# A change to a kernel

A Trainium2 kernel in raw Bass. Each change is traced through the code before it is run; then its result is given, and at the end why.

## The inputs

The reference program's inputs, by name, type and shape:

~~~text
L0_attn_hidden_states: float32 [8, 512, 128]
L0_attn_norm_w: float32 [128]
L0_attn_in_proj_w: float32 [128, 5152]
L0_attn_conv_w: float32 [3072, 4]
L0_attn_conv_b: float32 [3072]
L0_attn_dt_bias: float32 [32]
L0_attn_A_log: float32 [32]
L0_attn_D: float32 [32]
L0_attn_gate_norm_w: float32 [2048]
L0_attn_out_proj_w: float32 [2048, 128]
L0_ffn_ln1_g: float32 [128]
L0_ffn_ln1_b: float32 [128]
L0_ffn_w1: float32 [512, 128]
L0_ffn_b1: float32 [512]
L0_ffn_ln2_g: float32 [512]
L0_ffn_ln2_b: float32 [512]
L0_ffn_w2: float32 [128, 512]
L0_ffn_b2: float32 [128]
~~~

## The kernel

This version passes the check below. Parts that the changes do not touch are left out, as marked.

~~~python
from contextlib import ExitStack
import numpy as np
import concourse.bass as bass
from concourse import mybir
F32 = mybir.dt.float32
F32R = mybir.dt.float32r
BF16 = mybir.dt.bfloat16
ALU = mybir.AluOpType
ACT = mybir.ActivationFunctionType
AX_X = mybir.AxisListType.X
P = 128
NB, S, DM = 8, 512, 128
H, HP, G, NS, KW = 32, 64, 8, 64, 4
DI = H * HP
CH = S // P
NCH = NB * CH
UNITS, R = G // 2, 4
SLOTS = UNITS * R
TILES = 10
CONVS = 6
HID = 512
HT = HID // P
# ... lines 23 to 25 left out
DPROJ = DT0 + H
PLAN = [[2], [3, 4], [1, 0], [5]]
TAPS = [[(2, 1), (2, 2), (2, 3)], [(3, 1), (3, 2), (4, 1), (3, 3), (4, 2), (4, 3)],
        [(1, 1), (0, 1), (1, 2), (1, 3), (0, 2), (0, 3)], [(5, 1), (5, 2), (5, 3)]]
CONV_ORDER = [(q, t) for q in range(UNITS) for r in range(R) for t in PLAN[r]]
NCONV = len(CONV_ORDER)
def tap_numbers():
    found, n = {}, 0
    for q in range(UNITS):
        for r in range(R):
            for t, shift in TAPS[r]:
                found[q, t, shift] = n
                n += 1
    return found
TAP = tap_numbers()
NTAP = len(TAP)
# ... lines 42 to 50 stand in the diff
XO_SLOT = LAG_OUT
def back(b, n, lag):
    m = n - lag
    while m < 0:
        b, m = b - 1, m + SLOTS
    if isinstance(b, int) and not 0 <= b < NB:
        return None
    return b, m
def following(b):
    return None if isinstance(b, int) and b + 1 >= NB else b + 1
def misc_plan():
    plan = []
    for q in range(UNITS):
        for r in range(R):
            n = 4 * q + r
            if r == 0:
# ... lines 67 to 81 left out
MISC = misc_plan()
# ... lines 83 to 95 left out
def build(nc, hid_in, norm_w, in_w, conv_w, conv_b, dt_bias, a_log, d_skip, gnorm_w, out_w,
          ln1_g, ln1_b, w1, b1, ln2_g, ln2_b, w2, b2, out):
    ctx = ExitStack()
    with ctx:
# ... lines 100 to 103 left out
        def sem(name):
            return ctx.enter_context(nc.semaphore(name))
# ... lines 106 to 113 left out
        w_out = sb("w_out", [P, SLOTS, DM])
# ... lines 115 to 123 left out
        w2x = sb("w2x", [P, HT, WCOL])
        fg1 = sb("fg1", [P, 1])
        fb1 = sb("fb1", [P, 2])
        b1p = sb("b1p", [P, HT])
        b1s = sb("b1s", [P, HT])
        b2row = sb("b2row", [P, DM])
        bias2 = sb("bias2", [P, DM])
        qdiag = sb("qdiag", [P, DM])
# ... lines 132 to 134 left out
        xn_dram = nc.dram_tensor("xn_scratch", (P, NCH, DM), F32, kind="Internal").ap()
        res_dram = nc.dram_tensor("residual_scratch", (P, NCH, DM), F32, kind="Internal").ap()
        x1_dram = nc.dram_tensor("x1_scratch", (P, NCH, DM), F32, kind="Internal").ap()
        xn_hi = sb("xn_hi", [P, 2, S], F32R)
        xn_lo = sb("xn_lo", [P, 2, S], F32R)
        xn_stage = sb("xn_stage", [P, CH, DM])
        r_stage = sb("r_stage", [P, CH, DM])
# ... lines 142 to 163 left out
        bank = [pb(f"bank{i}", [P, S]) for i in range(8)]
        proj_bank, bc_bank, misc_bank, y_bank, out_bank = bank[0:2], bank[2:4], bank[4:6], bank[6], bank[7]
        def x_bank(b):
            return bank[6] if b == 0 else bank[b % 2]
        def tile_bank(b, n, t):
            if isinstance(b, int) and b == 0 and n < R:
                return bank[FIRST_BANKS[CONV_ORDER.index((0, t))]]
# ... lines 171 to 177 left out
        xg = [t.rearrange("p (c d) -> p c d", d=DM) for t in quarter]
# ... lines 179 to 182 left out
        mean, var = mv_in[:, :, 0], mv_in[:, :, 1]
        var_eps, root, newton, r1, r2, r12, res_scale, res_bias = (stat[:, 256 + 32 * i:288 + 32 * i] for i in range(8))
        ones_p = stat[:, 512:640]
        da3 = work[:, 4096:5632].bitcast(BF16).rearrange("p (k b i) -> p k b i", k=3, b=NB)
        pr3 = raw_w[:, 2048:3584].bitcast(BF16).rearrange("p (k b i) -> p k b i", k=3, b=NB)
        xn_cm = (sq, rbs)
        w_dt = raw_w2[:, DT0 - 4096:DT0 - 4096 + H]
        prod = raw_w[:, 1024:2048]
        zeros = bt[:, 0, :]
        da_cols, pr_cols = (t[:, :].rearrange("p (c b i) -> p c b i", c=CH, b=NB) for t in (da_parts, pr_parts))
        w_loaded = [sem(f"w_loaded_{q}") for q in range(UNITS)]
        aux_loaded = sem("aux_loaded")
        w2_loaded = sem("w2_loaded")
        wo_loaded = sem("wo_loaded")
        small_loaded = sem("small_loaded")
        x_loaded = [sem(f"x_loaded_{i}") for i in range(4)]
# ... lines 199 to 204 stand in the diff
        wdt_done = sem("wdt_done")
        xn0_t = sem("xn0_t")
        in_stats = sem("in_stats")
        in_aggr = sem("in_aggr")
        rstep_v = sem("rstep_v")
        rstep_a = sem("rstep_a")
        xn_done = sem("xn_done")
        xn_t = sem("xn_t")
        xn_copied = sem("xn_copied")
        resid = sem("resid")
        w_norm = sem("w_norm")
        whi = sem("whi")
        wlo = sem("wlo")
        raw_parts = sem("raw_parts")
        raw_parts_v = sem("raw_parts_v")
        da_part = sem("da_part")
# ... lines 221 to 260 left out
        hstep = sem("hstep")
# ... lines 262 to 271 left out
        rbc_copied = sem("rbc_copied")
        normed = sem("normed")
        x1_done = sem("x1_done")
# ... lines 275 to 292 left out
        f_add = sem("f_add")
        f_mm2 = sem("f_mm2")
# ... lines 295 to 297 left out
        f_out = sem("f_out")
        f_stored = sem("f_stored")
# ... lines 300 to 324 left out
        def raw_t(i):
            return work[:, 1024 * i:1024 * i + 1024].rearrange("p (c d) -> p c d", d=DM)
        qw, qt = conv[:, 0:2, :], conv[:, 2:4, :]
        ones = xn_stage[:, 0, :]
        qs = xn_stage[:, 1, :]
        q_magic = qs[:, 40:41]
        free_h = w_hi[:, 0:UNITS - 1, :, :].rearrange("p q t d -> p (q t d)")
        fhi = [free_h[:, S * k:S * k + S] for k in (0, 1)]
        flo = [free_h[:, S * k:S * k + S] for k in (2, 3)]
        dt_flat = dt_all[:, :, :].rearrange("p c h -> p (c h)")
        homes = [chan[:, 1, :], chan[:, 2, :], dt_flat[:, 0:S], dt_flat[:, S:2 * S], cbs[:, 0, :], cbs[:, 1, :], gate[:, 0, :]]
        fx = [t.rearrange("p (c d) -> p c d", d=DM) for t in homes] + [r_stage[:, :, :]]
        fxn = [t.rearrange("p (c d) -> p c d", d=DM) for t in (chan[:, 5, :], xdt[:, 0, :])]
        g2row, b2beta = chan[:, 3, :], chan[:, 4, :]
        fsq = [[xdt[:, 1, :], xdt[:, 2, :]], [chan[:, 3, :]] * 2, [chan[:, 4, :]] * 2, [cdec[:, 0, :]] * 2]
        fge = lm[:, :, :, :].rearrange("p (k a) b s -> p k (a b) s", k=2)
        fst = xn_stage[:, 2:4, :].rearrange("p c d -> p (c d)")
        bn_x = fst[:, 0:6 * CH].rearrange("p (c k) -> p c k", k=6)
# ... lines 343 to 354 stand in the diff
                eng.wait_ge(s, value)
        def item(i):
            return 0 <= i < NB
        def tile_sources(q):
            found = []
            bsrc = raw_w2[:, P * q:P * q + P]
            csrc = raw_w2[:, G * NS + P * q:G * NS + P * q + P]
            found.append((0, (bsrc, lambda w: w[:, q, 0, :])))
            found.append((1, (csrc, lambda w: w[:, q, 1, :])))
            for t0, at in ((2, X0), (CONVS, Z0)):
                src = raw_w[:, at + 512 * q:at + 512 * q + 512].rearrange("p (a r d) -> p r a d", a=2, r=R)
                found.append((t0, (src, lambda w, t0=t0: w[:, q, t0:t0 + R, :].rearrange("p r (a d) -> p r a d", a=2))))
            return found
        NSMALL = 2 + 2 * UNITS * 2 + 4 + 4
        def conv_of(b, ci):
            return (sq, rbs)[ci - 4][:, :] if b == 0 and ci in (4, 5) else conv[:, ci % 4, :]
# ... lines 371 to 376 left out
        def _(sp):
# ... lines 378 to 385 left out
            with nc.allow_non_contiguous_dma(reason="small parameters"):
# ... lines 387 to 389 left out
                for a in range(2):
                    half = slice(HP * a, HP * a + HP)
                    for q in range(UNITS):
                        sp.dma_start(cw[half, q, 2:CONVS, :],
                                     conv_w[0:DI].rearrange("(q a r p) k -> q a p r k", q=UNITS, a=2, r=R)[q, a]).then_inc(small_loaded, 16)
                        sp.dma_start(cb_bias[half, q, 2:CONVS],
                                     conv_b[0:DI].rearrange("(q a r p) -> q a p r", q=UNITS, a=2, r=R)[q, a]).then_inc(small_loaded, 16)
                for t, at in ((0, DI), (1, DI + G * NS)):
                    sp.dma_start(cw[:, :, t, :], conv_w[at:at + G * NS].rearrange("(q p) k -> p q k", p=P)).then_inc(small_loaded, 16)
                    sp.dma_start(cb_bias[:, :, t], conv_b[at:at + G * NS].rearrange("(q p) -> p q", p=P)).then_inc(small_loaded, 16)
# ... lines 400 to 412 left out
            with nc.allow_non_contiguous_dma(reason="small parameters"):
                for a in range(2):
                    half = slice(HP * a, HP * a + HP)
                    for q in range(UNITS):
                        sp.dma_start(gnw[half, R * q:R * q + R],
                                     gnorm_w.rearrange("(q a r p) -> q a p r", q=UNITS, a=2, r=R)[q, a]).then_inc(aux_loaded, 16)
                        sp.dma_start(dskip[half, R * q:R * q + R],
# ... lines 420 to 441 left out
            def batch(b):
# ... lines 443 to 446 left out
                if not (isinstance(b, int) and b == 0):
                    sp.wait_ge(x1_done, b)
# ... lines 449 to 456 left out
            sp.dma_start(qw[:, 0, :].rearrange("p (t d) -> p t d", d=DM), w1.rearrange("(t p) d -> p t d", p=P)).then_inc(q_load, 16)
            sp.dma_start(qw[:, 1, :], w2).then_inc(q_load, 16)
            sp.dma_start(b2row[:, :], b2.rearrange("(o h) -> o h", o=1).broadcast_to([P, DM])).then_inc(b2_load, 16)
            def load(i):
                sp.dma_start(fx[i], x1_dram[:, CH * i:CH * i + CH, :]).then_inc(f_loaded[i], 16)
            sp.wait_ge(cdec_done, NB * SLOTS - R)
            sp.wait_ge(skipped, NB * SLOTS - 7)
            load(0)
            load(1)
            sp.wait_ge(skipped, NB * SLOTS - 6)
            sp.dma_start(g2row, ln2_g.rearrange("(o h) -> o h", o=1).broadcast_to([P, HID])).then_inc(rows_load, 16)
            sp.wait_ge(skipped, NB * SLOTS - 5)
            sp.dma_start(b2beta, ln2_b.rearrange("(o h) -> o h", o=1).broadcast_to([P, HID])).then_inc(rows_load, 16)
            sp.wait_ge(xdt_done, 2 * CH * NB * SLOTS)
            load(2)
            load(3)
            sp.wait_ge(m_done, NB * SLOTS)
            load(4)
# ... lines 475 to 484 stand in the diff
            gp.memset(neghalf[:, :], -0.5).then_inc(consts, 1)
            gp.memset(eps_c[:, :], EPS).then_inc(consts, 1)
            gp.memset(zeros, 0.0).then_inc(consts, 1)
            gp.memset(blockones[:, :], 0.0).then_inc(consts, 1)
            gp.wait_ge(consts, 5)
            i4 = ident4[:, :].rearrange("p (c i) -> p c i", c=CH)
            gp.affine_select(out=i4, in_=i4, compare_op=ALU.not_equal, fill=1.0, base=0,
                             pattern=[[0, CH], [-1, P]], channel_multiplier=1).then_inc(ident_done, 1)
            gp.wait_ge(ident_done, 1)
            for a in range(2):
                gp.memset(blockones[HP * a:HP * a + HP, a:a + 1], 1.0).then_inc(consts, 1)
                gp.wait_ge(consts, 6 + a)
            gp.memset(sel[:, :, :], 0.0).then_inc(consts, 1)
            gp.wait_ge(consts, 8)
            def select_rows(k, q):
                part = sel[32 * k:32 * k + 32, :, :].rearrange("k (q r) (a c) -> k q r a c", r=R, a=2)
# ... lines 501 to 517 left out
            def slot(b, n):
# ... lines 519 to 528 left out
                def normalise():
                    if back(b, n, LAG_NORM) is None:
                        return
                    bb, m = back(b, n, LAG_NORM)
                    if b == NB and m >= LATE_M:
                        return
                    v = m // R
                    after(gp, rbc_copied, UNITS, bb, v)
                    after(gp, sq_done, SLOTS, bb, m)
                    gp.tensor_tensor(gated[:, v % 2, m % R, :], gated[:, v % 2, m % R, :], rbs[:, :], ALU.mult).then_inc(normed, 1)
                def decay_product():
                    if back(b, n, LAG_M) is None:
                        return
                    bb, m = back(b, n, LAG_M)
                    mq, mr = divmod(m, R)
                    after(gp, cb_copied, 2 * UNITS, bb, 2 * mq + 1)
                    after(gp, xw_done, NXW * SLOTS, bb, NXW * (m + 1) - 1)
                    gp.tensor_tensor(lm[:, mr, :, :], lm[:, mr, :, :], cbs[:, :, :], ALU.mult).then_inc(m_done, 1)
                def square_sum():
                    if yy is None or yy[1] % R == 0:
                        return
                    bb, m = yy
                    after(gp, sq_done, SLOTS, bb, m)
                    after(gp, ssum_step, 3 * UNITS, bb, 3 * (m // R) + m % R - 2)
                    gp.tensor_tensor(ssum[:, m // R % 2, :], ssum[:, m // R % 2, :], sq[:, :], ALU.add).then_inc(ssum_step, 1)
                def root():
                    if back(b, n, LAG_VAR) is None:
                        return
                    bb, m = back(b, n, LAG_VAR)
                    v = m // R
                    after(gp, var_copied, UNITS, bb, v)
                    after(gp, rexp_done, UNITS, bb, v - 1)
# ... lines 561 to 568 stand in the diff
                    square_sum()
                    decay_product()
                else:
                    normalise()
                    decay_product()
                    square_sum()
            def row_root(i):
                if not item(i):
                    return
                gp.wait_ge(f_xaggr, CH * i + CH)
                gp.tensor_tensor(ve_x, mv_x[:, :, 1], eps_c[:, 0:CH], ALU.add).then_inc(f_xeps, 1)
                gp.wait_ge(f_xeps, i + 1)
                reach(gp, f_xn, CH * i)
                gp.tensor_tensor(r_x, ve_x, neghalf[:, 0:CH], ALU.pow).then_inc(f_xr, 1)
            def hidden_root(i):
                if not item(i):
                    return
                gp.wait_ge(f_y, 2 * i + 2)
                reach(gp, f_out, CH * i)
                gp.tensor_tensor(r_h, ve_h, neghalf[:, 0:CH], ALU.pow).then_inc(f_hr, 1)
            def add_bias(i):
# ... lines 590 to 593 left out
                gp.tensor_tensor(fx[i], fx[i], bias2[:, :].unsqueeze(1).broadcast_to([P, CH, DM]), ALU.add).then_inc(f_xb, 1)
            def add_squares(i):
                if not item(i):
                    return
                total = fsq[0][i % 2]
                gp.wait_ge(f_add_v, i + 1)
                for t in range(2, HT):
                    gp.wait_ge(f_sq, HT * i + t + 1)
                    reach(gp, f_add, (HT - 2) * i + t - 2)
                    gp.tensor_tensor(total, total, fsq[t][0], ALU.add).then_inc(f_add, 1)
# ... lines 604 to 624 left out
        def _(act):
# ... lines 626 to 630 left out
            def raw_copy(b):
# ... lines 632 to 634 left out
                act.activation(xn_cm[b % 2][:, :], bank[b % 2][:, :], ACT.Copy).then_inc(xn_copied, 1)
            def scale_weights(q):
                act.wait_ge(w_loaded[q], 16)
                for at in (X0, Z0):
                    src = raw_w[:, at + 512 * q:at + 512 * q + 512]
# ... lines 640 to 644 left out
            def start_tile(k):
# ... lines 646 to 650 left out
                act.activation(conv_of(0, k), bank[FIRST_BANKS[k]][:, :], ACT.Identity,
# ... lines 652 to 664 left out
            act.activation(xn_hi[:, 0, :], bank[6][:, :], ACT.Copy).then_inc(hi_done, 1)
# ... lines 666 to 691 left out
            for h in range(2):
                act.wait_ge(pr_t, 4 * h + 4)
                act.activation(da3[:, 0, 4 * h:4 * h + 4, 1:P], bank[2 + h][:, :].rearrange("p (b i) -> p b i", i=P)[:, :, 1:P],
# ... lines 695 to 710 left out
            def slot(b, n):
# ... lines 712 to 714 left out
                def weigh():
# ... lines 716 to 722 left out
                    for c in range(CH - 1):
                        for a in range(2):
                            half = slice(HP * a, HP * a + HP)
                            act.activation(xw[:, mr % 2, c, half], xdt[:, mr, P * c + HP * a:P * c + HP * a + HP], ACT.Copy,
# ... lines 727 to 736 left out
                def activate(k):
# ... lines 738 to 748 left out
                    elif t == 1:
# ... lines 750 to 753 left out
                def scale_x():
# ... lines 755 to 759 left out
                    for c in range(CH):
                        for a in range(2):
                            at = P * c + HP * a
                            head = 8 * (m // R) + 4 * a + r
                            dt_h = dt_all[:, bass.ds(bb * CH + c, 1), head:head + 1].rearrange("p c h -> p (c h)")
                            act.activation(xdt[:, r, at:at + HP], misc_of("xt", n)[:, at:at + HP], ACT.Copy, scale=dt_h).then_inc(xdt_done, 1)
# ... lines 766 to 817 left out
                def copy_factor():
# ... lines 819 to 827 left out
                    act.activation(rbs[:, :], misc_of("rbc", n), ACT.Copy).then_inc(rbc_copied, 1)
# ... lines 829 to 837 left out
                elif r == 1:
# ... lines 839 to 848 left out
                elif r == 2:
# ... lines 850 to 865 left out
            def gelu(i, t):
                act.wait_ge(f_mm1, HT * i + t + 1)
                if t == 0:
                    act.wait_ge(y_ready, NB * SLOTS - (2 if i == 0 else 0))
                    act.wait_ge(q_b1s, 1)
                    reach(act, f_mm2, i - 1)
                act.activation(fge[:, i % 2, t, :], h_bank[t % 2][:, :], ACT.Gelu, scale=qs[:, 12:13],
                               bias=b1s[:, t:t + 1]).then_inc(f_gelu, 1)
            def hidden_square(i, t):
                act.wait_ge(f_gelu, HT * i + t + 1)
                if t == 0:
                    act.wait_ge(skipped, NB * SLOTS - R)
                    act.wait_ge(q_rows, 2)
                    reach(act, f_mm2, i - 1)
                elif t == 1:
                    reach(act, f_add_v, i)
                else:
                    reach(act, f_add, (HT - 2) * (i - 1) + t - 1)
                act.activation(fsq[t][i % 2], fge[:, i % 2, t, :], ACT.Square).then_inc(f_sq, 1)
            def high_rows(i):
                if not item(i):
                    return
                act.wait_ge(f_t, i + 1)
                reach(act, f_mm1, HT * (i - 1))
                act.activation(fhi[i % 2], bank[0][:, :], ACT.Copy, scale=fg1[:, :]).then_inc(f_hi, 1)
            def step(i):
                gelu(i, 0)
                gelu(i, 1)
                high_rows(i + 1)
# ... lines 895 to 910 left out
            for k in range(SLOTS):
                act.activation(w_out[:, k, :], w_out[:, k, :], ACT.Copy, scale=gnw[:, k:k + 1]).then_inc(wo_scaled, 1)
            for n in range(R + 1, SLOTS):
                slot(0, n)
            for b in range(1, NB - 1):
                for n in range(SLOTS):
                    slot(b, n)
            for n in range(SLOTS):
                slot(NB - 1, n)
            for n in range(SLOTS):
                slot(NB, n)
                if n == 1:
                    act.wait_ge(q_load, 32)
                    for k in range(2):
                        act.activation(qt[:, k, :], qw[:, k, :], ACT.Abs, accum_out=qs[:, k:k + 1]).then_inc(q_abs, 1)
                if n == 4:
# ... lines 927 to 939 stand in the diff
                    act.wait_ge(q_t, 2)
                    act.activation(w2x[:, :, 0:DM], bank[3][:, :].rearrange("p (t d) -> p t d", d=DM), ACT.Copy).then_inc(q_copied, 1)
        @block.vector
        def _(dve):
            V = nc.vector
            V.memset(ones_p, 1.0).then_inc(ones_done, 1)
            V.memset(da3[:, :, :, 0:1].rearrange("p k b i -> p (k b) i"), 0.0)
            for i in range(4):
                dve.wait_ge(x_loaded[i], 16)
                for c in range(8):
                    V.bn_stats(bn_in[:, 8 * i + c, :], xg[i][:, c, :]).then_inc(in_stats, 1)
                dve.wait_ge(in_stats, 8 * i + 8)
                for c in range(8):
                    V.bn_aggr(mv_in[:, 8 * i + c, :], bn_in[:, 8 * i + c, :]).then_inc(in_aggr, 1)
            dve.wait_ge(in_aggr, NCH)
            step = 0
# ... lines 956 to 960 left out
            for k, r in enumerate((r1, r2)):
# ... lines 962 to 968 left out
                if k == 0:
                    dve.wait_ge(col_sum, 1)
                    V.scalar_tensor_tensor(out=w_dt, in0=bank[7][:, 0:H], scalar=-1.0 / DM, in1=w_dt,
# ... lines 972 to 979 left out
            def normalise_input(first, last):
                for k in range(first, last):
# ... lines 982 to 986 left out
            V.tensor_tensor(xn_lo[:, 0, :], bank[6][:, :], xn_hi[:, 0, :].bitcast(F32), ALU.subtract).then_inc(lo_done, 1)
# ... lines 988 to 1002 left out
            def slot(b, n):
# ... lines 1004 to 1022 left out
                def taps(first, last):
                    if real:
                        for t, shift in TAPS[r][first:last]:
                            conv_tap(t, shift)
                def state_step(c):
# ... lines 1028 to 1031 left out
                    if c == 0:
                        after(dve, s_ready, SLOTS, bb, m)
                        after(dve, y_ready, SLOTS, bb, m - 2)
                        V.tensor_copy(hpk[:, m % 2, 0, :], sbank[:, 0:NS]).then_inc(hstep, 1)
                    else:
                        after(dve, hstep, 3 * SLOTS, bb, 3 * m + c - 1)
                        V.scalar_tensor_tensor(out=hpk[:, m % 2, c, :], in0=hpk[:, m % 2, c - 1, :],
                                               scalar=pend[:, m % R, c:c + 1], in1=sbank[:, NS * c:NS * c + NS],
                                               op0=ALU.mult, op1=ALU.add).then_inc(hstep, 1)
# ... lines 1041 to 1059 left out
                def output_rows():
# ... lines 1061 to 1066 left out
                    V.tensor_tensor(xs, out_bank[:, :].rearrange("p (c d) -> p c d", d=DM), xs, ALU.add).then_inc(x1_done, 1)
# ... lines 1068 to 1082 left out
                elif r == 1:
# ... lines 1084 to 1092 left out
                elif r == 2:
# ... lines 1094 to 1112 left out
                if b == NB and n >= LATE_M + LAG_NORM - SLOTS and back(b, n, LAG_NORM) is not None:
                    bb, m = back(b, n, LAG_NORM)
                    v = m // R
                    after(dve, rbc_copied, UNITS, bb, v)
# ... lines 1117 to 1124 left out
            for k in range(2):
                dve.wait_ge(dt_mm, 4 * k + 4)
                V.tensor_tensor(raw3[:, 16 * k:16 * k + 16, :], bank[2 + k][:, :].rearrange("p (c h) -> p c h", h=H),
# ... lines 1128 to 1150 left out
            for h in range(2):
                dve.wait_ge(da_part, h + 1)
                V.tensor_tensor(rest[0][:, 4 * h:4 * h + 4, :], bank[2 + h][:, :].rearrange("p (b i) -> p b i", i=P),
                                da3[:, 0, 4 * h:4 * h + 4, :], ALU.subtract).then_inc(da_rest, 1)
                for b in range(4 * h, 4 * h + 4):
                    V.tensor_tensor_scan(prod[:, P * b:P * b + P], bank[2 + h][:, P * (b % 4):P * (b % 4) + P], zeros[:, :], 1.0,
# ... lines 1157 to 1167 left out
            def row_stats(i):
# ... lines 1169 to 1172 left out
                else:
                    dve.wait_ge(x1_done, NB)
                reach(dve, f_xn, CH * i)
                for c in range(CH + 1):
                    if c > 0:
                        dve.wait_ge(f_xstats, CH * i + c)
                    if c < CH:
                        V.bn_stats(bn_x[:, c, :], fx[i][:, c, :]).then_inc(f_xstats, 1)
                    if c > 0:
                        V.bn_aggr(mv_x[:, c - 1, :], bn_x[:, c - 1, :]).then_inc(f_xaggr, 1)
            def row_normalise(i):
                if not item(i):
                    return
                dve.wait_ge(f_xr, i + 1)
                reach(dve, f_t, i - 1)
                if i == 0:
                    dve.wait_ge(skipped, NB * SLOTS - R)
                if i == 1:
                    dve.wait_ge(y_ready, NB * SLOTS - 3)
                for c in range(CH):
                    V.tensor_scalar(fxn[i % 2][:, c, :], fx[i][:, c, :], mv_x[:, c, 0:1], r_x[:, c:c + 1],
                                    ALU.subtract, ALU.mult).then_inc(f_xn, 1)
            def low_rows(i):
                if not item(i):
                    return
                dve.wait_ge(f_hi, i + 1)
                reach(dve, f_mm1, HT * (i - 1))
                V.scalar_tensor_tensor(out=flo[i % 2], in0=bank[0][:, :], scalar=fg1[:, :], in1=fhi[i % 2].bitcast(F32),
                                       op0=ALU.mult, op1=ALU.subtract).then_inc(f_lo, 1)
# ... lines 1202 to 1208 stand in the diff
                V.tensor_tensor(ms_h, ms_h, ms_h, ALU.mult).then_inc(f_ms, 1)
                dve.wait_ge(f_ms, 3 * i + 3)
                for h in range(2):
                    reach(dve, f_hr, i)
                    V.scalar_tensor_tensor(out=ve_h[:, 2 * h:2 * h + 2].unsqueeze(2), in0=squares(i, h), scalar=HID * EPS,
                                           in1=ms_h[:, 2 * h:2 * h + 2].unsqueeze(2), op0=ALU.add, op1=ALU.subtract).then_inc(f_y, 1)
            def results(i):
                if not item(i):
                    return
                dve.wait_ge(f_hr, i + 1)
# ... lines 1219 to 1224 stand in the diff
                if not item(i):
                    return
                dve.wait_ge(f_sq, HT * i + 2)
                V.tensor_tensor(fsq[0][i % 2], fsq[0][i % 2], fsq[1][0], ALU.add).then_inc(f_add_v, 1)
            def step(i):
                hidden_variance(i - 2)
                row_stats(i + 2)
                results(i - 2)
                low_rows(i + 1)
                row_normalise(i + 2)
                first_squares(i)
            for n in range(R, SLOTS):
                if n == R + 2:
                    dve.wait_ge(pr_moved, MOVES)
                slot(0, n)
            for b in range(1, NB - 1):
                for n in range(SLOTS):
                    slot(b, n)
            qn = 0
            q_mean, q_scale, q_inv, q_neg, q_gain, q_sum = (qs[:, 4 + 4 * k:6 + 4 * k] for k in (0, 1, 2, 4, 5, 6))
# ... lines 1245 to 1254 left out
            def quantise_first():
                dve.wait_ge(q_tot, 1)
                qchain(V.tensor_scalar(q_mean, bank[0][:, 0:2], 1.0 / (HID * DM), EPS, ALU.mult, ALU.max))
# ... lines 1258 to 1268 left out
            def hidden_bias():
                dve.wait_ge(q_b1, 1)
                V.scalar_tensor_tensor(out=b1s[:, :].unsqueeze(2), in0=bank[3][:, 0:2 * HT].rearrange("p (t k) -> p t k", k=2)[:, :, 0:1],
                                       scalar=q_inv[:, 0:1], in1=b1p[:, :].unsqueeze(2), op0=ALU.mult, op1=ALU.add).then_inc(q_b1s, 1)
            def centre_second():
                dve.wait_ge(q_acc, 2)
                V.memset(w2x[:, :, DM:WCOL], float(HID) ** -0.5)
                qchain(V.tensor_scalar(q_neg, qs[:, 16:18], -1.0 / HID, None, ALU.mult))
                qchain(V.tensor_scalar(q_gain, q_inv, float(HID) ** 0.5, None, ALU.mult))
                V.tensor_scalar(qw[:, 1, :], qw[:, 1, :], q_neg[:, 0:1], q_gain[:, 1:2], ALU.add, ALU.mult).then_inc(q_w2, 1)
                qchain(V.tensor_tensor(q_sum, qs[:, 16:18], q_inv, ALU.mult))
                V.tensor_scalar(qdiag[:, :], ident, q_sum[:, 1:2], None, ALU.mult).then_inc(q_diag, 1)
            for n in range(SLOTS):
                slot(NB - 1, n)
            for n in range(SLOTS):
                slot(NB, n)
                if n == 0:
                    V.memset(ones, 1.0).then_inc(q_ones, 1)
                    V.memset(q_magic, -MAGIC).then_inc(q_ones, 1)
                if n == 1:
                    row_stats(0)
                if n == 3:
                    quantise_first()
                if n == 4:
                    row_normalise(0)
                    row_stats(1)
# ... lines 1295 to 1304 stand in the diff
                    dve.wait_ge(b2_load, 16)
                    V.tensor_tensor(bias2[:, :], bank[4][:, 0:DM], b2row[:, :], ALU.add).then_inc(q_bias2, 1)
                for i in DVE_STEPS.get(n, ()):
                    step(i)
        @block.tensor
        def _(pe):
            MM, TR = nc.tensor.matmul, nc.tensor.transpose
            pe.wait_ge(ident_done, 1)
            def transpose_xn(src, dst):
                for c in range(CH):
                    last = TR(dst[:, P * c:P * c + P], src[:, c, :], ident)
                last.then_inc(xnt_ready, 1)
            def dt_products(b):
                pe.wait_ge(xn_copied, b + 1)
                pe.wait_ge(wdt_done, 1)
                for c in range(CH):
                    at = H * (CH * (b % 4) + c)
                    last = MM(bank[2 + b // 4][:, at:at + H], xn_cm[b % 2][:, P * c:P * c + P], w_dt, start=True, stop=True)
                last.then_inc(dt_mm, 1)
            def misc_free(b, n, kind, k=0):
                at = misc_position(kind, n, k)
                bb = b
                while True:
                    at -= 2
                    if at < 0:
                        at, bb = at + len(MISC), bb - 1
                        if isinstance(bb, int) and bb < 0:
                            return
                    pn, pkind, lag, pk = MISC[at]
# ... lines 1334 to 1342 left out
                elif pkind == "bt":
                    after(pe, bt_copied, UNITS, wb, wm // R)
                elif pkind == "xt":
                    xdt_there(pe, wb, wm)
                elif pkind == "s":
                    after(pe, hstep, 3 * SLOTS, wb, 3 * wm + 2)
                elif pkind == "var":
                    after(pe, var_copied, UNITS, wb, wm // R)
                elif pkind == "rbc":
                    after(pe, rbc_copied, UNITS, wb, wm // R)
# ... lines 1353 to 1368 left out
            def project(b, n, t, who):
# ... lines 1370 to 1381 left out
                MM(out_b, wh, hi, start=True, stop=False)
                MM(out_b, wh, lo, start=False, stop=False)
                MM(out_b, wl, hi, start=False, stop=True).then_inc(z_ready if t == "z" else proj_ready, 1)
            def spread(bb, m, k):
# ... lines 1386 to 1398 left out
                MM(bc_bank[i % 2][:, :].rearrange("p (c i) -> p c i", c=CH), sel[:, m, first:first + P],
                   (pr_cols if k == 2 else da_cols)[:, :, bb, :], start=True, stop=True).then_inc(bc_ready, 1)
            def slot(b, n):
# ... lines 1402 to 1408 left out
                def transposes():
# ... lines 1410 to 1415 left out
                    for c in range(CH):
                        last = TR(misc_of("xt", n)[:, P * c:P * c + P], chan[:, chan_of(mq, 2 + mr), P * c:P * c + P], ident)
                    last.then_inc(xt_ready, 1)
# ... lines 1419 to 1422 left out
                def states():
# ... lines 1424 to 1430 left out
                    for c in range(CH - 1):
                        for a in range(2):
                            half = slice(HP * a, HP * a + HP)
                            last = MM(misc_of("s", n)[half, NS * c:NS * c + NS], bt[:, c, half], xw[:, m % 2, c, half],
                                      start=True, stop=True)
                    last.then_inc(s_ready, 1)
                def out_product():
# ... lines 1438 to 1444 left out
                    if m == 0:
                        after(pe, x1_done, 1, bb, -1)
                        pe.wait_ge(wo_scaled, SLOTS)
                    for c in range(CH):
                        tok = slice(P * c, P * c + P)
                        last = MM(out_bank[:, tok], gated[:, (m // R) % 2, m % R, tok], w_out[:, m, :],
                                  start=(m == 0 and c == 0), stop=(m == SLOTS - 1 and c == CH - 1))
                    last.then_inc(out_step, 1)
# ... lines 1453 to 1455 left out
                def y_within():
# ... lines 1457 to 1462 left out
                    for c in range(CH):
                        tok = slice(P * c, P * c + P)
                        for a in range(2):
                            half = slice(HP * a, HP * a + HP)
                            MM(y_bank[half, tok], xdt[:, mr, P * c + HP * a:P * c + HP * a + HP], lm[:, mr, a, tok],
                               start=(c == 0), stop=False)
                def y_states():
# ... lines 1470 to 1473 left out
                    after(pe, hstep, 3 * SLOTS, bb, 3 * m + 2)
                    after(pe, cdec_done, SLOTS, bb, m)
                    for c in range(1, CH):
                        tok = slice(P * c, P * c + P)
                        for a in range(2):
                            half = slice(HP * a, HP * a + HP)
                            last = MM(y_bank[half, tok], hpk[half, m % 2, c - 1, :], cdec[half, mr, tok], start=False, stop=(c == CH - 1))
                    last.then_inc(y_ready, 1)
                def variance():
# ... lines 1483 to 1488 left out
                    for c in range(CH):
                        last = MM(misc_of("var", n)[:, 2 * c:2 * c + 2], ssum[:, v % 2, P * c:P * c + P], blockones[:, :], start=True, stop=True)
                    last.then_inc(var_ready, 1)
                def b_transposes():
# ... lines 1493 to 1495 left out
                    for c in range(CH):
                        last = TR(misc_of("bt", n)[:, P * c:P * c + P], chan[:, 0, P * c:P * c + P], ident)
                    last.then_inc(bt_ready, 1)
# ... lines 1499 to 1501 left out
                def cb_products():
# ... lines 1503 to 1509 left out
                    for c in range(CH):
                        tok = slice(P * c, P * c + P)
                        for a in range(2):
                            half = slice(HP * a, HP * a + HP)
                            last = MM(misc_of("cb", n, a)[:, tok], chan[half, 0, tok], chan[half, chan_of(v, 1), tok],
                                      start=True, stop=True)
                            if c == CH - 1:
                                last.then_inc(cb_ready, 1)
                def factor_transposes():
# ... lines 1519 to 1524 left out
                    for c in range(CH):
                        last = TR(misc_of("rbc", n)[:, P * c:P * c + P], rexp[:, 2 * c:2 * c + 2, :].rearrange("p a d -> p (a d)"), ident)
                    last.then_inc(rbc_ready, 1)
# ... lines 1528 to 1545 left out
                elif r == 1:
# ... lines 1547 to 1557 left out
                elif r == 2:
# ... lines 1559 to 1579 left out
            def first_product(i, t):
# ... lines 1581 to 1583 left out
                reach(pe, f_gelu, HT * i + t - 1)
# ... lines 1585 to 1588 left out
                MM(h_bank[t % 2][:, :], w, fhi[i % 2], start=True, stop=False)
                MM(h_bank[t % 2][:, :], w, flo[i % 2], start=False, stop=True).then_inc(f_mm1, 1)
            def row_transposes(i):
                if not item(i):
                    return
                pe.wait_ge(f_xn, CH * i + CH)
                reach(pe, f_lo, i)
                if i == 0:
                    pe.wait_ge(q_step, 1)
                for c in range(CH):
                    last = TR(bank[0][:, P * c:P * c + P], fxn[i % 2][:, c, :], ident)
                last.then_inc(f_t, 1)
            def second_product(i, c):
                if not item(i):
                    return
                half = c // 2
                if c == 0:
# ... lines 1606 to 1612 stand in the diff
                        pe.wait_ge(skipped, NB * SLOTS)
                    elif k == 2:
                        pe.wait_ge(q_bias2, 1)
                at = WCOL * (c % 2)
# ... lines 1617 to 1623 stand in the diff
                    return
                pe.wait_ge(f_add, (HT - 2) * (i + 1))
                for c in range(CH):
                    at = 2 * WCOL + 2 * (c % 2)
                    MM(result_bank(i, c // 2)[:, at:at + 2], fsq[0][i % 2][:, P * c:P * c + P], ones[:, 0:2], start=True, stop=True)
            def step(i):
                first_product(i, 0)
                first_product(i, 1)
                row_transposes(i + 1)
                second_product(i - 1, 0)
                first_product(i, 2)
                second_product(i - 1, 1)
                first_product(i, 3)
# ... lines 1637 to 1642 stand in the diff
                    pe.wait_ge(xn_copied, b - 1)
                for c in range(CH):
                    last = TR(bank[b % 2][:, P * c:P * c + P], xg[b // 2][:, CH * (b % 2) + c, :], ident)
                last.then_inc(xn_t, 1)
            raw_transposes(0)
            raw_transposes(1)
            pe.wait_ge(w_norm, 1)
            pe.wait_ge(ones_done, 1)
            MM(bank[7][:, 0:H], ones_p, w_dt, start=True, stop=True).then_inc(col_sum, 1)
            for b in range(2, NB):
                raw_transposes(b)
                dt_products(b - 2)
                if b == 6:
                    pe.wait_ge(xn_done, CH)
                    for c in range(CH):
                        last = TR(bank[6][:, P * c:P * c + P], raw_t(0)[:, c, :], ident)
                    last.then_inc(xn0_t, 1)
# ... lines 1660 to 1667 left out
            for b in range(NB):
                last = TR(bank[2 + b // 4][:, P * (b % 4):P * (b % 4) + P], wk[4][:, P * b:P * b + P], ident).then_inc(pr_t, 1)
# ... lines 1670 to 1679 left out
            for n in range(SLOTS):
                slot(NB, n)
                if n == 2:
# ... lines 1683 to 1685 left out
                    MM(bank[0][:, 0:2], ones, qs[:, 0:2], start=True, stop=True).then_inc(q_tot, 1)
                if n == 4:
                    pe.wait_ge(q_one, 1)
                    pe.wait_ge(cdec_done, NB * SLOTS)
                    for t in range(HT):
                        last = TR(bank[2][:, P * t:P * t + P], qt[:, 0, P * t:P * t + P], ident)
                    last.then_inc(q_t, 1)
                if n == 5:
                    pe.wait_ge(q_copied, 1)
                    for t in range(HT):
                        last = MM(bank[3][:, 2 * t:2 * t + 2], w1q[:, P * t:P * t + P].bitcast(F32), fb1[:, :], start=True, stop=True)
                    last.then_inc(q_b1, 1)
                if n == 6:
                    row_transposes(0)
                for i in PE_STEPS.get(n, ()):
                    step(i)
                if n == 6:
                    pe.wait_ge(q_w2, 1)
                    pe.wait_ge(q_b1s, 1)
                    for t in range(HT):
                        last = TR(bank[3][:, P * t:P * t + P], qw[:, 1, P * t:P * t + P], ident)
                    last.then_inc(q_t, 1)
# ... lines 1708 to 1713 stand in the diff
        "L0_ffn_b2"]
def kernel(**inputs):
    import concourse.bacc as _bacc
    from concourse.bass_utils import run_bass_kernel_spmd as _run
    nc = _bacc.Bacc("TRN2", target_bir_lowering=False, num_devices=1)
    arrays, args = {}, []
    for name in _INS:
        a = np.ascontiguousarray(inputs[name])
        arrays[f"in_{name}"] = a
        args.append(nc.dram_tensor(f"in_{name}", a.shape, mybir.dt.from_np(a.dtype), kind="ExternalInput").ap())
    out = nc.dram_tensor("out_tokens", (NB, S, DM), F32, kind="ExternalOutput").ap()
    build(nc, *args, out)
    r = _run(nc, [arrays], core_ids=[0])
    return r.results[0]["out_tokens"]
~~~

## The check

Each version is built for the chip and then run in the instruction-level simulator with its race detector on. The run must end, and the outputs must be finite and agree with the reference within bounds. A version can fail by a data race, a semaphore race, a deadlock, NaN or inf, wrong values, a read of memory that it has not written, or a refusal by the build. The simulator fills memory that was never written with NaN and refuses most reads of bytes that still belong to an earlier tile. The race detector takes semaphore waits and drains, with what follows from them, as order. Queue order serves between TensorE's matmuls and transposes, except in the row-tile case below; on another engine it does not order a compute instruction's write after an earlier compute instruction's read, whatever the distance. It also counts as data races, when nothing orders them, two engines on one PSUM bank and 32-partition quadrant, reads included; two matmuls from different row tiles of one tiling mode into one bank and quadrant; and two Pool instructions in which different Q7 cores both read or both write the same 16 partitions, the cores being counted from each operand's start partition. A wait on an engine's compute instruction covers its earlier compute instructions. Most reads of SBUF or PSUM bytes last written under another tensor's name are refused, padding included.

## Change 1, to the kernel above

~~~diff
--- before.py
+++ after.py
@@ -42,9 +42,10 @@
 LAG_SSD, LAG_M, LAG_STATE, LAG_Y, LAG_SUM, LAG_VAR, LAG_FACTOR, LAG_NORM, LAG_OUT = 4, 5, 6, 7, 8, 12, 13, 14, 15
 NXW = 2 * (CH - 1)
 LATE_M = SLOTS - 8
-PE_STEPS = {6: (0,), 8: (1,), 10: (2,), 14: (3,), 15: (4, 5, 6, 7, 8)}
+PE_STEPS = {6: (0,), 8: (1,), 10: (2,), 14: (3,), 15: (4, 5, 6, 7)}
 ACT_STEPS = {7: (0,), 8: (1,), 13: (2,), 14: (3,), 15: (4, 5, 6, 7)}
 DVE_STEPS = {7: (0,), 8: (1,), 13: (2,), 14: (3,), 15: (4, 5, 6, 7, 8, 9)}
+RESULT_BANKS = [3, 6, 4] * 3 + [7, 5, 3, 6, 4, 7, 5]
 POOL_STEPS = {7: (0,), 8: (1,), 13: (2,), 14: (3,), 15: (4, 5, 6, 7, 8, 9)}
 WCOL = DM + 2
 XN_SLOT = 7
@@ -199,6 +200,8 @@
         consts = sem("consts")
         ident_done = sem("ident_done")
         sel_done = sem("sel_done")
+        f_tail = sem("f_tail")
+        gelu_there = sem("gelu_there")
         ones_done = sem("ones_done")
         warm = sem("warm")
         col_sum = sem("col_sum")
@@ -343,12 +346,16 @@
         mv_x = fst[:, 32:32 + 2 * CH].rearrange("p (c k) -> p c k", k=2)
         ve_x, r_x = fst[:, 48:48 + CH], fst[:, 64:64 + CH]
         ms_h, ve_h, r_h = fst[:, 128:128 + CH], fst[:, 144:144 + CH], fst[:, 160:160 + CH]
-        h_bank, res_bank = (bank[1], bank[2]), (bank[3], bank[6], bank[4])
+        h_bank = (bank[1], bank[2])
         def result_bank(i, half):
-            return res_bank[(2 * i + half) % 3]
+            return bank[RESULT_BANKS[2 * i + half]]
         def sums(i, half):
+            if i == NB - 1:
+                return h_bank[0][:, 4 * half:4 * half + 4].rearrange("p (c k) -> p c k", k=2)[:, :, 0:1]
             return result_bank(i, half)[:, 0:2 * WCOL].rearrange("p (c k) -> p c k", k=WCOL)[:, :, DM:DM + 1]
         def squares(i, half):
+            if i == NB - 1:
+                return h_bank[0][:, 8 + 4 * half:12 + 4 * half].rearrange("p (c k) -> p c k", k=2)[:, :, 0:1]
             return result_bank(i, half)[:, 2 * WCOL:2 * WCOL + 4].rearrange("p (c k) -> p c k", k=2)[:, :, 0:1]
         def reach(eng, s, value):
             if value > 0:
@@ -475,10 +482,14 @@
             load(5)
             sp.wait_ge(gated_done, NB * SLOTS - 3)
             load(6)
-            for i in range(NB):
+            for i in range(NB - 1):
                 sp.wait_ge(f_out, CH * i + CH)
                 sp.dma_start(out[i].rearrange("(c p) d -> p c d", p=P), fx[i]).then_inc(f_stored, 16)
-            sp.wait_ge(f_stored, 16 * NB)
+            for h in range(2):
+                sp.wait_ge(f_out, CH * (NB - 1) + 2 * h + 2)
+                sp.dma_start(out[NB - 1].rearrange("(c p) d -> p c d", p=P)[:, 2 * h:2 * h + 2, :],
+                             fx[NB - 1][:, 2 * h:2 * h + 2, :]).then_inc(f_stored, 16)
+            sp.wait_ge(f_stored, 16 * (NB + 1))
         @block.gpsimd
         def _(gp):
             gp.memset(ident4[:, :], 0.0).then_inc(consts, 1)
@@ -561,8 +572,12 @@
                     gp.tensor_tensor(rtok[:, :], vtok[:, :], neghalf[:, 0:2 * CH], ALU.pow).then_inc(rstd_done, 1)
                 gate_product()
                 if r == 0:
-                    decay_product()
-                    normalise()
+                    if b == NB:
+                        normalise()
+                        decay_product()
+                    else:
+                        decay_product()
+                        normalise()
                     root()
                 elif r == 3:
                     normalise()
@@ -927,13 +942,14 @@
                     act.wait_ge(q_t, 1)
                     act.wait_ge(q_ones, 2)
                     act.activation(w1q[:, :], bank[2][:, :], ACT.Identity, bias=q_magic).then_inc(q_copied, 1)
+                if n == 5:
+                    act.activation(qs[:, 42:43], q_magic, ACT.Gelu).then_inc(gelu_there, 1)
                 if n == 6:
+                    high_rows(0)
                     for k in range(2):
                         act.wait_ge(q_rows, k + 1)
                         act.activation(qw[:, 0, :], (qw[:, 1, :], qt[:, 1, :])[k], ACT.Copy, accum_out=qs[:, 16 + k:17 + k]).then_inc(q_acc, 1)
                         act.wait_ge(q_acc, k + 1)
-                if n == 7:
-                    high_rows(0)
                 for i in ACT_STEPS.get(n, ()):
                     step(i)
                 if n == 7:
@@ -1202,7 +1218,10 @@
             def hidden_variance(i):
                 if not item(i):
                     return
-                dve.wait_ge(f_mm2, i + 1)
+                if i < NB - 1:
+                    dve.wait_ge(f_mm2, i + 1)
+                else:
+                    dve.wait_ge(f_tail, 1)
                 for h in range(2):
                     V.tensor_copy(ms_h[:, 2 * h:2 * h + 2].unsqueeze(2), sums(i, h)).then_inc(f_ms, 1)
                 dve.wait_ge(f_ms, 3 * i + 2)
@@ -1219,6 +1238,8 @@
                 dve.wait_ge(f_xb, i + 1)
                 for c in range(CH):
                     at = WCOL * (c % 2)
+                    if i == NB - 1 and c >= 2:
+                        dve.wait_ge(f_tail, c)
                     V.scalar_tensor_tensor(out=fx[i][:, c, :], in0=result_bank(i, c // 2)[:, at:at + DM], scalar=r_h[:, c:c + 1],
                                            in1=fx[i][:, c, :], op0=ALU.mult, op1=ALU.add).then_inc(f_out, 1)
             def first_squares(i):
@@ -1295,10 +1316,10 @@
                 if n == 5:
                     quantise_second()
                 if n == 6:
+                    low_rows(0)
+                    hidden_bias()
                     row_normalise(1)
-                    hidden_bias()
                 if n == 7:
-                    low_rows(0)
                     centre_second()
                 if n == 8:
                     dve.wait_ge(q_const, 1)
@@ -1606,7 +1627,14 @@
                     pe.wait_ge(f_gelu, HT * i + HT)
                 if c % 2 == 0:
                     k = 2 * i + half
-                    reach(pe, f_out, 2 * (k - 3) + 2)
+                    users = [j for j in range(k) if RESULT_BANKS[j] == RESULT_BANKS[k]]
+                    if users:
+                        pe.wait_ge(f_out, 2 * users[-1] + 2)
+                    elif RESULT_BANKS[k] == 7:
+                        pe.wait_ge(x1_done, NB)
+                    elif RESULT_BANKS[k] == 5:
+                        pe.wait_ge(rbc_copied, NB * UNITS)
+                        pe.wait_ge(hstep, 3 * NB * SLOTS)
                     if k == 0:
                         pe.wait_ge(q_copied, 2)
                     elif k == 1:
@@ -1617,7 +1645,10 @@
                 for t in range(HT):
                     last = MM(result_bank(i, half)[:, at:at + WCOL], fge[:, i % 2, t, P * c:P * c + P], w2x[:, t, :],
                               start=(t == 0), stop=(t == HT - 1))
-                if c == CH - 1:
+                if i == NB - 1:
+                    if c >= 2:
+                        last.then_inc(f_tail, 1)
+                elif c == CH - 1:
                     last.then_inc(f_mm2, 1)
             def square_sums(i):
                 if not item(i):
@@ -1637,6 +1668,20 @@
                 second_product(i - 1, 2)
                 square_sums(i - 1)
                 second_product(i - 1, 3)
+            def last_item():
+                i = NB - 1
+                second_product(i, 0)
+                second_product(i, 1)
+                for c in range(CH):
+                    for t in range(HT):
+                        MM(h_bank[0][:, 2 * c:2 * c + 2], fge[:, i % 2, t, P * c:P * c + P], w2x[:, t, DM:WCOL],
+                           start=(t == 0), stop=(t == HT - 1))
+                pe.wait_ge(f_add, (HT - 2) * (i + 1))
+                for c in range(CH):
+                    last = MM(h_bank[0][:, 8 + 2 * c:10 + 2 * c], fsq[0][i % 2][:, P * c:P * c + P], ones[:, 0:2], start=True, stop=True)
+                last.then_inc(f_tail, 1)
+                second_product(i, 2)
+                second_product(i, 3)
             def raw_transposes(b):
                 pe.wait_ge(x_loaded[b // 2], 16)
                 if b >= 2:
@@ -1708,6 +1753,7 @@
                     pe.wait_ge(q_diag, 1)
                     pe.wait_ge(hstep, 3 * NB * SLOTS)
                     MM(bank[4][:, 0:DM], ones, qdiag[:, :], start=True, stop=True).then_inc(q_const, 1)
+            last_item()
 _INS = ["L0_attn_hidden_states", "L0_attn_norm_w", "L0_attn_in_proj_w", "L0_attn_conv_w", "L0_attn_conv_b",
         "L0_attn_dt_bias", "L0_attn_A_log", "L0_attn_D", "L0_attn_gate_norm_w", "L0_attn_out_proj_w",
         "L0_ffn_ln1_g", "L0_ffn_ln1_b", "L0_ffn_w1", "L0_ffn_b1", "L0_ffn_ln2_g", "L0_ffn_ln2_b", "L0_ffn_w2",
~~~

### Trace

1. Hunks in order.
- PE_STEPS drops step 8; `RESULT_BANKS` gives 16 banks, one per half item.
- Semaphores `f_tail` and `gelu_there` are added.
- `result_bank` uses the table; `sums` and `squares` of item 7 move to bank 1, columns 0..7 and 8..15.
- The last store is split in two; the final wait becomes 16*9.
- Pool runs `normalise` before `decay_product` at r == 0 when b == NB.
- ACT gets a dummy Gelu at n == 5 into `qs[:, 42:43]`; `high_rows(0)` moves to the head of n == 6.
- `hidden_variance(7)` waits on `f_tail`; `results(7)` waits on it for c >= 2.
- DVE `low_rows(0)` moves to n == 6 and `hidden_bias` goes before `row_normalise(1)`.
- `second_product` gets waits by bank; item 7 increments `f_tail`; `last_item` is added.

2. Table and waits. k = 0..15 gives 3,6,4,3,6,4,3,6,4,7,5,3,6,4,7,5. For k = 3 the last user is 0, so the wait is f_out >= 2, as before. For k = 14, `users` is [9] and f_out >= 20; half item 9 is item 4, c = 2 and 3, whose outputs reach 20. For k = 15, `users` is [10] and f_out >= 22, which is item 5 after c = 1. Both counts are right.

3. First use of banks 7 and 5. k = 9 waits `x1_done` >= NB, the last DVE read of `out_bank`. k = 10 waits `rbc_copied` >= 32 and `hstep` >= 384. The full MISC order is left out, but "rbc" has the longest lag of the listed misc kinds and hstep covers the states. No conflict is seen in the printed lines.

4. Is `h_bank[0]` free when `last_item` writes it? `second_product(7, 0)` does `pe.wait_ge(f_gelu, HT * i + HT)`, that is 32, so every gelu read of bank 1 is complete. The four sum groups run one after another, each with start on t == 0 and stop on t == 3; a later start clears bits, not data, and closed groups keep their values. Square sums at columns 8..15 follow `f_add` >= 16. The views: c = 2h, 2h+1 at 4h..4h+3 and 8+4h..11+4h, shape [P,2,1], matching ms_h and ve_h. This closes.

5. Does `f_tail` count properly? The last square sum gives 1, c = 2 gives 2, c = 3 gives 3. `hidden_variance(7)` waits 1, which also covers c = 0 and 1, issued earlier on TensorE; matmuls complete in program order, the Trainium skill's TensorE page states. f_mm2 ends at 7; the printed readers ask for at most i-1 = 6, and hidden_variance(6) asks for 7. One engine increments `f_tail`, so no mixed-increment race.

6. The DVE reads of item 7. c = 0 and 1 read bank 7, and PE writes only bank 5 from then on. Next c = 2: `dve.wait_ge(f_tail, c)` with c = 2, then `in0=result_bank(i, c // 2)[:, at:at + DM]`, which is half 1, k = 15, bank 5, columns 0..127. Meanwhile `second_product(i, 3)` writes `result_bank(i, half)` with half = 3 // 2 = 1, also bank 5, columns 130..259.

7. Does something order those two? The columns are disjoint, but the check counts two engines on one bank and quadrant. f_tail = 2 is raised by the last matmul of c = 2, before the c = 3 matmuls. For c = 3 the branch `if c % 2 == 0` is skipped, so PE takes no wait; the c == 0 wait is skipped too. So PE does not wait for DVE's c = 2 read, and DVE's value 2 does not cover the c = 3 matmuls. DVE's other waits for this item, `f_hr` >= 8 and `f_xb` >= 8, derive from f_tail >= 1 through `f_y` and the Pool root, or from additions to fx; none comes from the c = 3 matmuls.

8. Could timing hide it? After f_tail = 1 DVE still does copies, squares, variance and a Pool power before c = 2, while PE needs eight short matmuls. In time the accesses probably do not overlap. The detector takes only waits and drains as order, however, so the pair stands unordered. In the old code DVE waited f_mm2 after c = 3, and hence after all writes of both halves; that cover is gone for item 7. The Trainium skill's PSUM page likewise asks for semaphore guarding by bank and quadrant rather than address.

9. Deadlock through `high_rows(0)`? ACT at n == 6 waits f_t >= 1; PE does `row_transposes(0)` after slot(NB, 6), waiting f_xn >= 4 from DVE at n == 4. DVE `low_rows(0)` at n == 6 waits f_hi, then `row_normalise(1)` feeds PE's `row_transposes(1)` in step(0). No cycle: PE at n == 6 needs gelu(0,0) from ACT at n == 7, reached after `q_rows` waits whose producer lines are left out but which nothing printed ties to PE step(0). `hidden_bias` waits q_b1, given by PE at n == 5.

10. Pool order: n = 0 gives normalise m = 2 (v = 0) and n = 4 gives m = 6 (v = 1); n = 8 gives m = 10 >= LATE_M and returns. Factor lag 13 puts those rbc copies at slots 13 and 17 of batch 7's count, that is NB slot 1 for v = 1, before n = 4. The swap changes no buffer and waits for nothing that its own decay product supplies.

11. Stores: seven full plus two halves make nine, 144. The halves wait f_out >= 30 and 32. The first half's DMA reads fx[7] rows 0..1 while DVE writes rows 2..3, different bytes. The dummy Gelu reads q_magic after `q_ones` >= 2 at n == 4 and writes column 42, which no printed read uses. `gelu_there` has no waiter, which harms nothing.

12. `last_item` progress: f_out >= 20 comes from results(4) in DVE step(6), and f_out >= 22 from results(5) in step(7); neither needs `f_tail`. The run can reach its end.

13. Weighing. Values look right and nothing stalls. The one fault is the DVE read of bank 5 for c = 2 against the unordered TensorE writes of c = 3 into the same bank and quadrants. The dependence is missing on every schedule. The forecast is a data race through a PSUM bank conflict.

Verdict before the run: it fails with a data race (chance of passing: 8 in 100).

### Result

The version failed with a data race.

~~~text
PsumBankConflict: PSUM bank conflict (core 0): DVE READ(bank5) and the earlier PE WRITE(bank5) both use PSUM bank 5, partitions 0-31, and nothing orders them: the earlier instruction is PE instruction #5959 and engine DVE is only synchronized with PE instructions through #5955.
Prior Instruction I-19833 :  PE Matmult out=[dt.float32@bank5_set+130:[[512, 128], [1, 130]]] in=[dt.float32@w2x_set+390:[[520, 128], [1, 130]], dt.float32@lm_set+3968:[[4096, 128], [1, 128]]] start_tensor_calc=False stop_tensor_calc=True tile_size=(128, 128) tile_position=(0, 0)  update:S[f_tail]++1
Current Instruction I-11438 : DVE TensorScalarPtr wait:S[f_tail]>=2 out=[dt.float32@r_stage_set+256:[[512, 128], [1, 128]]] in=[dt.float32@bank5_set:[[512, 128], [1, 128]], dt.float32@xn_stage_set+418:[[512, 128], [1, 1]], dt.float32@r_stage_set+256:[[512, 128], [1, 128]]] op0=AluOpType.mult reverse0=False op1=AluOpType.add reverse1=False apply_transpose=False is_tensor_scalar_addr=False is_scalar_tensor_tensor=True is_tensor_tensor_scan=False negate_second_output=False  update:S[f_out]++1
~~~

## Trying a fix

Steps 6 and 7 found this: I-19833, PE #5959, is the c = 3 matmul at bank 5 column 130; I-11438 is DVE's c = 2 read, its `f_tail` >= 2 reaching only #5955. That read must wait for the third increment, already present; result placement can stay.

~~~diff
--- before.py
+++ after.py
@@ -1240,5 +1240,5 @@
                     at = WCOL * (c % 2)
                     if i == NB - 1 and c >= 2:
-                        dve.wait_ge(f_tail, c)
+                        dve.wait_ge(f_tail, CH - 1)
                     V.scalar_tensor_tensor(out=fx[i][:, c, :], in0=result_bank(i, c // 2)[:, at:at + DM], scalar=r_h[:, c:c + 1],
                                            in1=fx[i][:, c, :], op0=ALU.mult, op1=ALU.add).then_inc(f_out, 1)
~~~

`f_tail` reaches 3 at the last c = 3 matmul, and `CH - 1` is 3, so both DVE reads of bank 5 now follow every TensorE write there. PE's remaining matmuls wait for no later DVE output, so no cycle arises. The c = 0 and 1 outputs still wait only for the first increment. `f_out` still ends at 32. The remaining risk is a later fault, or values not yet compared, behind the first message. Chance of passing: 91 in 100.

The patched version passed the check.

The patched version passed in the simulator; it was not run on a chip. The patch cures the fault: the c = 2 read now follows every bank 5 write. It gives up overlapping that read with the c = 3 product; the finer `f_tail` waits otherwise stay. A TensorE wait for `f_out` >= 31 before c = 3 would be another place. For c = 0 and 1, "only" holds among `f_tail` waits; `f_hr` and `f_xb` are awaited too.

## Why change 1 failed

The deciding rule stands in the check and the message: two engines on one bank and quadrant need order, whatever the columns. Before the change, `dve.wait_ge(f_mm2, i + 1)` came after c = 3 and covered the read.

The Trainium skill's PSUM page makes overlap of this kind, even at disjoint columns, a hardware error with wrong data. No run shows whether the two accesses would meet in time on a chip.

The trace in hindsight. Steps 6 and 7 decided it, and they hold. Recounts hold: `f_out` 20 and 22 for k = 14 and 15, `f_add` 16, `f_gelu` 32, nine stores making 144.

Step 3 rested on the left-out MISC plan, step 9 on unseen `q_rows` producers, and step 10 partly on unseen slot bodies. The failing run got as far as item 7, c = 2, so it did not stop earlier on those, and the patched version keeps their lines and passes; that settles them for the simulator only. Step 8's guess that the accesses do not overlap in time stays open.

To carry over. When one completion wait is split into finer ones so that reading can begin earlier, check for each early read whether the producer's next writes go to the same PSUM bank and quadrant; disjoint columns do not separate two engines.
